# A change to a kernel

A Trainium2 kernel in raw Bass. Each change is traced through the code before it is run; then its result is given, and at the end why.

## The inputs

The reference program's inputs, by name, type and shape:

~~~text
x: float32 [100000, 128]
src: int32 [25000]
dst: int32 [25000]
edge_attr_50: float32 [25000, 50]
edge_weight: float32 [25000]
L0_gnn_W_n2m: float32 [128, 64]
L0_gnn_W_edge: float32 [50, 64]
L0_gnn_W_q: float32 [64, 64]
L0_gnn_b_q: float32 [64]
L0_gnn_W_k: float32 [64, 64]
L0_gnn_b_k: float32 [64]
L0_gnn_W_v: float32 [64, 64]
L0_gnn_b_v: float32 [64]
L0_gnn_W_e: float32 [64, 64]
L0_gnn_W_skip: float32 [64, 64]
L0_gnn_b_skip: float32 [64]
L0_gnn_W_beta: float32 [192, 1]
L0_gnn_W_m2n: float32 [64, 128]
L1_gnn_w1: float32 [128, 128]
L1_gnn_w2: float32 [128, 128]
L1_gnn_b: float32 [128]
~~~

## The kernel

This version passes the check below. Parts that the changes do not touch are left out, as marked.

~~~python
from contextlib import ExitStack
import concourse.bass as bass
from concourse import mybir
F32 = mybir.dt.float32
BF16 = mybir.dt.bfloat16
I32 = mybir.dt.int32
ALU = mybir.AluOpType
ACT = mybir.ActivationFunctionType
AX_X = mybir.AxisListType.X
P = 128
D = 128
DM = 64
R = 50
H = 4
C = DM // H
NJ = 4
GN = NJ * P
U = 4
EPS = 1e-5
TOP = 88.0
FAR = 1e38
NZ = 3
NP = 1
QSCALE = 1.0 / C ** 0.5
def wait(eng, sem, value):
    if not (isinstance(value, int) and value <= 0):
        eng.wait_ge(sem, value)
def live(k, lag, n):
    return not isinstance(k, int) or 0 <= k - lag < n
def back(k, u, it, lag):
    return k - lag, (u - lag) % U, it + (u - lag) // U
def uses(n, slot):
    return -(-(n - slot) // U)
def run_steps(eng, n, lag, step):
    first, whole = max(1, -(-lag // U)), (n - 1) // U
    for k in range(first * U):
        step(k, k % U, k // U)
    with eng.Fori(first, whole) as it:
        for u in range(U):
            step(it * U + u, u, it)
    for k in range(whole * U, n + lag):
        step(k, k % U, k // U)
def gnn_kernel(nc, x, xT, src, dst, ea, eaT, ew, w_n2mT, w_edgeT, w_q, b_q, w_k, b_k, w_v, b_v,
               w_e, w_skip, b_skip, w_beta, w_m2n, w_1, w_2, b_1, out):
    N = x.shape[0]
    E = src.shape[1]
    T = -(-E // (P * U)) * U
    EP = P * T
    G = -(-N // (GN * U)) * U
    assert G == T and G * GN - N < GN and EP - E < T
    VLAST = T - (EP - E)
    T2 = T // 2
    T4 = T // NJ
    h_tab = nc.dram_tensor("h_tab", (N, D), F32, kind="Internal").ap()
    hd_scr = nc.dram_tensor("hd_scr", (T2, P, 2 * D), F32, kind="Internal").ap()
    dst_tab = nc.dram_tensor("dst_s", (EP + 2, 1), I32, kind="Internal").ap()
    ea_s = nc.dram_tensor("ea_s", (EP, R), F32, kind="Internal").ap()
    ea_t = ea_s.rearrange("(p t) r -> p t r", p=P)
    eaT_s = nc.dram_tensor("eaT_s", (T2, R, 2 * P), F32, kind="Internal").ap()
    src_tab = nc.dram_tensor("src_s", (E, 1), I32, kind="Internal").ap()
    ew_tab = nc.dram_tensor("ew_s", (E, 1), F32, kind="Internal").ap()
    dst_s, src_s, ew_s = (tab.rearrange("n a -> a n") for tab in (dst_tab, src_tab, ew_tab))
    with ExitStack() as ctx:
        def sb(name, shape, dt=F32):
            return ctx.enter_context(nc.sbuf_tensor(name, shape, dt))
        def sem(name):
            return ctx.enter_context(nc.semaphore(name))
        pt = ctx.enter_context(nc.psum_tensor("pt", [P, 2, 512], F32))
        pk = ctx.enter_context(nc.psum_tensor("pk", [P, 2, 512], F32))
        pd = ctx.enter_context(nc.psum_tensor("pd", [P, 2, NJ, 256], F32))
        pd_bank = pd[:, :, :, :].rearrange("p s (b j) n -> p s b (j n)", b=2)
        big = sb("big", [P, D * (T + 1)])
        xT_two = big[:, :].rearrange("p (t n) -> p t n", t=T + 1)
# ... lines 74 to 78 left out
        def scan_part(first, n):
            return scan_buf[:, H * first:H * (first + n)].rearrange("p (h t) -> p h t", h=H)
# ... lines 81 to 104 left out
        hpre = sb("hpre", [P, U, GN])
        hout_own = sb("hout", [P, 2, GN])
        hout = [hout_own[:, 0, :], hout_own[:, 1, :],
                scan_buf[:, U * GN:(U + 1) * GN], scan_buf[:, (U + 1) * GN:(U + 2) * GN]]
        idx2 = sb("idx2", [P, U, 2], I32)
        em = sb("em", [P, 2, NJ])
        ep = sb("ep", [P, 2, NJ])
        beta = sb("beta", [P, 2, NJ])
        stats = sb("stats", [P, U, NJ // 2, 2, 3])
        lv = sb("lv", [P, U, NJ // 2, 2])
        rs = sb("rs", [P, U, NJ // 2, 2])
        nb = sb("nb", [P, U, NJ // 2, 2])
        def rs_of(ju, i):
            return rs[:, ju, i // 2, i % 2:i % 2 + 1]
        def nb_of(ju, i):
            return nb[:, ju, i // 2, i % 2:i % 2 + 1]
        def mean_of(ju, i):
            return stats[:, ju, i // 2, i % 2, 1:2]
        ident = sb("ident", [P, P])
        a_kv = sb("a_kv", [P, 2 * DM])
        a_q = sb("a_q", [P, DM])
        b_kvq = sb("b_kvq", [P, 3 * DM])
        w_sx = sb("w_sx", [P, 2 * D + 1])
        r_o = sb("r_o", [P, 2, 2 * D + 1])
        r_c = sb("r_c", [DM, D + 1])
        ones3 = sb("ones3", [P, P], BF16)
        bias3 = sb("bias3", [P, 3 * D + 1], BF16)
        w1_sb = sb("w1_sb", [P, D])
        w2_sb = sb("w2_sb", [P, D])
        bias_x2 = bias3[:, 0:D + 1].rearrange("p (a n) -> p a n", a=1).to_broadcast([P, 2, D + 1])
        bias_z4 = bias3[:, 2 * D + 1:3 * D + 1].rearrange("p (a n) -> p a n", a=1).to_broadcast([P, NJ, D])
        n2mT = hpre[0:DM, 0, 0:D]
        kvq_w = hpre[0:DM, 0, D:D + 3 * DM]
        e_w = hpre[0:DM, 0, 320:384]
        skip_w = hpre[0:DM, 0, 384:448]
        edgeT = hpre[0:DM, 0, 448:448 + R]
        m2n_w = hpre[0:DM, 1, 0:D]
# ... lines 142 to 156 left out
        CH = EP // 8
# ... lines 158 to 160 left out
        rank_i = alpha[:, 0, :].bitcast(I32)
        rank1_i = alpha[:, 3, :].bitcast(I32)
        drop = val[:, 1, 10, :]
        drop_p = val[:, 1, 11, 0:1]
        drop_row = val[0:1, 1, 12, 0:P]
        drop_i = val[0:1, 1, 13, 0:1].bitcast(I32)
        one_dst, one_src, one_ew = (q_sb[:, 0, i:i + 1] for i in range(3))
        sum_a = hpre[:, 0, 0:D]
        sum_b = hpre[:, 0, D:2 * D]
        keepT = hpre[:, 0, 2 * D:3 * D]
        cumT = hpre[:, 1, 0:P + 1]
        carm = sb("carm", [P, H])
        carn = sb("carn", [P, DM + H])
        S = {n: sem(n) for n in (
            "w_in", "pad_in", "edge_in", "edge_in2", "padded", "id0", "id1", "fills", "gp_fill", "wprod", "wcopy",
            "rows", "r_o", "rows_in", "dsteps", "issued", "drops", "drop_in", "checked", "ordered",
            "g_all", "g_iota", "g_rank", "ranked", "g_one", "g_ea", "g_out", "g_back", "g_turn",
            "t_a", "xsT_a", "kv_a", "q_a", "v_a", "pr_a", "al_a",
            "mm_d1", "cl_d1", "em_d1", "ep_d1", "be_d1", "pre_d1", "bn_d1", "lv_d1", "rs_d1", "nb_d1", "na_d1",
            "sc", "sc_pe", "sc_act", "sc_pool",
            "os_b1", "t_b1", "oT_b1", "mm_b1", "cl_b1", "em_b1", "xb_b1", "ep_b1", "be_b1", "pre_b1", "bn_b1",
            "lv_b1", "rs_b1", "h_b1", "na_b1",
            "agg_b2", "run_b2", "t_d2", "hT_d2", "mm_d2", "u_d2", "bn_d2", "lv_d2", "rs_d2", "out_d2", "na_d2",
            "ag_c", "t_c", "tc_c", "mm_c", "u_c", "bn_c", "lv_c", "rs_c", "z_c")}
        ring = {n: [sem(f"{n}{u}") for u in range(U)] for n in (
            "xs_in", "xd_in", "ea_in", "xg_in", "xgT_in", "h_st",
            "xl_in", "hd_st", "h_sc", "hs_in", "hg_in", "z_st", "hd_in", "z_sc")}
        last = T // U * 16
        n0 = N - GN
        def node0(g):
            return n0 if isinstance(g, int) and g == G - 1 else g * GN
        def rows_of(tab, g):
            b = node0(g)
            if isinstance(b, int):
                return tab[b:b + GN, :].rearrange("(p j) f -> p (j f)", j=NJ)
            return tab[bass.ds(b, GN), :].rearrange("(p j) f -> p (j f)", j=NJ)
        def store_group(eng, tab, st, j, ju):
            if isinstance(j, int) and j == G - 1:
                for q in range(U):
                    eng.wait_ge(ring[st][q], last - (16 if q == ju else 0))
            eng.dma_start(rows_of(tab, j), hout[ju]).then_inc(ring[st][ju], 16)
        block = ctx.enter_context(nc.Block())
        @block.sync
        def _(sp):
# ... lines 205 to 239 left out
            def step_a(k, u, it):
                if live(k, 0, T):
                    if u % 2 == 0:
                        wait(sp, S["kv_a"], k - 2)
                        sp.dma_start(pair[0:R, u // 2, :], eaT_s[k // 2, :, :] if isinstance(k, int)
                                     else eaT_s[bass.ds(it * 2 + u // 2, 1), :, :].rearrange("a r n -> (a r) n"))\
                            .then_inc(ring["ea_in"][u // 2], 16)
                    wait(sp, S["pre_d1"], k - U + 1)
                    sp.dma_start(xg[:, u, :], rows_of(x, k)).then_inc(ring["xg_in"][u], 16)
                    wait(sp, S["mm_d1"], k - U + 1)
                    sp.dma_start(xgT[:, u, :], xT[k, :, :] if isinstance(k, int)
                                 else xT[bass.ds(k, 1), :, :].rearrange("a p n -> (a p) n"))\
                        .then_inc(ring["xgT_in"][u], 16)
                if live(k, 5, T):
                    j, ju, _ = back(k, u, it, 5)
                    wait(sp, S["na_d1"], j + 1)
                    store_group(sp, h_tab, "h_st", j, ju)
            run_steps(sp, T, 5, step_a)
            sp.wait_ge(S["xsT_a"], T)
            sp.wait_ge(S["pre_d1"], G)
            def step_b1(k, u, it):
                if live(k, 0, T2):
# ... lines 262 to 273 left out
            def step_b2(k, u, it):
                if live(k, 0, G):
                    wait(sp, S["u_d2"], k - U + 1)
                    sp.dma_start(xg[:, u, :], rows_of(h_tab, k)).then_inc(ring["hg_in"][u], 16)
# ... lines 278 to 295 left out
        def _(gp):
# ... lines 297 to 302 left out
            with gp.If(unsorted > 0):
# ... lines 304 to 310 left out
                def send(t, last_row, seen):
# ... lines 312 to 324 left out
                    for tab, one, i, top in ((src_tab[:, :], one_src.bitcast(I32), 0, top_edge),
                                             (ew_tab[:, :], one_ew, 0, top_edge),
                                             (ea_s[:, :], ea_in[:, 0, :], 0, top_edge),
                                             (dst_tab[:, :], one_dst.bitcast(I32), 1, top_place)):
                        gp.indirect_dma_start(out=tab, in_=one, in_offset=None, bounds_check=top, oob_is_err=False,
                                              out_offset=bass.IndirectOffsetOnAxis(ap=idx2[:, 0, i:i + 1], axis=0))\
                            .then_inc(S["g_out"], 16)
# ... lines 332 to 339 left out
                gp.dma_start(ew_t[0:P - 1, :], ew_s[0:1, 0:(P - 1) * T].rearrange("a (p t) -> (a p) t", t=T))\
                    .then_inc(S["g_back"], 16)
                gp.dma_start(ew_t[P - 1:P, 0:VLAST], ew_s[0:1, (P - 1) * T:E]).then_inc(S["g_back"], 16)
                for i, shift in enumerate((1, 0, 2)):
                    gp.dma_start(d_int[i], dst_s[0:1, shift:shift + EP].rearrange("a (p t) -> (a p) t", t=T))\
                        .then_inc(S["g_back"], 16)
                with gp.Fori(0, T2) as q:
                    for i in range(2):
                        gp.dma_start(ea_in[:, 0, :], ea_t[:, bass.ds(q * 2 + i, 1), :].rearrange("p a r -> p (a r)"))\
                            .then_inc(S["g_turn"], 16)
                        gp.wait_ge(S["g_turn"], q * 64 + (32 * i + 16))
                        gp.dma_start(eaT_s[bass.ds(q, 1), :, i * P:(i + 1) * P].rearrange("a r p -> p (a r)"),
                                     ea_in[:, 0, :], allow_slow_non_contiguous=True).then_inc(S["g_turn"], 16)
                        gp.wait_ge(S["g_turn"], q * 64 + (32 * i + 32))
                gp.wait_ge(S["g_back"], 7 * 16)
            gp.sem_inc(S["ordered"], 1)
            gp.wait_ge(S["dsteps"], 1)
            top_row = gp.to_reg(N - 1)
            for k in range(T):
                u = k % U
                if k >= U:
                    gp.wait_ge(S["t_a"], k - U + 1)
                gp.indirect_dma_start(out=ring_a[:, u, :], out_offset=None, in_=x[:, :],
                                      in_offset=bass.IndirectOffsetOnAxis(ap=gidx[:, k, 0:1], axis=0))\
                    .then_inc(ring["xs_in"][u], 16)
                gp.indirect_dma_start(out=ring_b[:, u, :], out_offset=None, in_=x[:, :],
                                      in_offset=bass.IndirectOffsetOnAxis(ap=gidx[:, k, 1:2], axis=0))\
                    .then_inc(ring["xd_in"][u], 16)
            gp.wait_ge(S["sc_act"], 2)
            vh = val[:, H - 1, :, :]
            gp.tensor_tensor(vh, vh, alpha[:, H - 1, :].rearrange("p (a t) -> p a t", a=1).to_broadcast([P, C, T]),
                             ALU.mult).then_inc(S["sc_pool"], 1)
            for q in range(U):
                gp.wait_ge(ring["h_st"][q], last)
            for k in range(T2):
                u = k % U
                gp.wait_ge(S["h_b1"], k + 1)
                gp.wait_ge(S["na_b1"], k + 1)
                for i in range(2):
                    gp.indirect_dma_start(out=h_tab[:, :],
                                          out_offset=bass.IndirectOffsetOnAxis(ap=sidx[:, 2 * k + i:2 * k + i + 1], axis=0),
                                          in_=hd2[:, u, i * D:(i + 1) * D], in_offset=None, bounds_check=top_row,
                                          oob_is_err=False).then_inc(ring["h_sc"][u], 16)
            for q in range(U):
# ... lines 384 to 386 left out
            for k in range(T + 3):
                if k < T:
                    u = k % U
                    if k >= U:
                        gp.wait_ge(S["agg_b2"], k - U + 1)
                    gp.indirect_dma_start(out=ring_a[:, u, :], out_offset=None, in_=h_tab[:, :],
                                          in_offset=bass.IndirectOffsetOnAxis(ap=gidx[:, k, 0:1], axis=0))\
                        .then_inc(ring["hs_in"][u], 16)
                j = k - 3
                if j >= 0:
                    gp.wait_ge(ring["hs_in"][j % U], 16 * (j // U + 1))
                    gp.tensor_tensor(agg[:, j, :], ring_a[:, j % U, :], ew_t[:, j:j + 1].to_broadcast([P, D]),
                                     ALU.mult).then_inc(S["agg_b2"], 1)
            for q in range(U):
                gp.wait_ge(ring["z_st"][q], last)
                gp.wait_ge(ring["hs_in"][q], last)
            for k in range(T):
# ... lines 404 to 406 left out
                gp.indirect_dma_start(out=out[:, :],
                                      out_offset=bass.IndirectOffsetOnAxis(ap=sidx[:, k:k + 1], axis=0),
                                      in_=hout[q % U][:, i * D:(i + 1) * D], in_offset=None, bounds_check=top_row,
                                      oob_is_err=False).then_inc(ring["z_sc"][q % U], 16)
        @block.tensor
        def _(pe):
# ... lines 413 to 417 left out
            pe.matmul(pt[:, 1, 0:D + 1], wnsT, r_c[:, :], start=True, stop=True).then_inc(S["wprod"], 1)
            pe.matmul(pd[0:1, 0, 0, 0:D + 1], bskip, r_c[:, :], start=True, stop=True).then_inc(S["wprod"], 1)
            pe.wait_ge(S["wcopy"], 5)
            pe.wait_ge(S["rows_in"], 4 * 16)
            pe.wait_ge(S["id1"], 1)
            for k in range(T + 1):
# ... lines 424 to 435 left out
                if k < T:
# ... lines 437 to 444 left out
                    if k > 1:
                        pe.wait_ge(S["pre_d1"], k - 1)
                    for b in range(2):
                        pe.matmul(pd[:, u % 2, 2 * b:2 * b + 2, 0:D + 1], ones3[:, :], bias_x2,
                                  start=True, stop=False)
                        for j in (2 * b, 2 * b + 1):
                            mm = pe.matmul(pd[:, u % 2, j, 0:D + 1], xgT[:, u, j * P:(j + 1) * P], w_sx[:, 0:D + 1],
                                           start=False, stop=j % 2 == 1)
                    mm.then_inc(S["mm_d1"], 1)
            pe.wait_ge(S["sc"], 1)
            pe.transpose(pt[0:H, 0, 0:P], sum_a[:, 0:H], ident[:, :])
# ... lines 456 to 482 left out
            def step_b2(k, u, it):
# ... lines 484 to 489 left out
                if live(k, 1, G):
                    g, gu, _ = back(k, u, it, 1)
                    wait(pe, S["hT_d2"], g + 1)
                    wait(pe, S["u_d2"], g - 1)
                    pe.matmul(pk[:, gu % 2, :].rearrange("p (j f) -> p j f", j=NJ), ones3[:, :], bias_z4,
                              start=True, stop=False)
                    for j in range(NJ):
                        mm = pe.matmul(pk[:, gu % 2, j * D:(j + 1) * D], xgT[:, gu % 2, j * P:(j + 1) * P],
                                       w1_sb[:, :], start=False, stop=j == NJ - 1)
                    mm.then_inc(S["mm_d2"], 1)
# ... lines 500 to 526 left out
                        o = pk[:, j % 2, i * D:(i + 1) * D]
                        pe.matmul(o, xgT[:, j % 2, i * P:(i + 1) * P], w1_sb[:, :], start=False, stop=False)
                        mm = pe.matmul(o, xgT[:, 2 + j % 2, i * P:(i + 1) * P], w2_sb[:, :], start=False,
                                       stop=i == NJ - 1)
                    mm.then_inc(S["mm_c"], 1)
        def inv_std(act, spread, per, log_v, r, mv_sem, lv_sem, rs_sem, j):
            wait(act, mv_sem, j + 1)
            act.activation(log_v, spread, ACT.Ln, bias=eps_c[:, 0:1], scale=per).then_inc(lv_sem, 1)
            wait(act, lv_sem, j + 1)
            act.activation(r, log_v, ACT.Exp, scale=-0.5).then_inc(rs_sem, 1)
        def exp_minus(act, e, logit, cl_sem, em_sem, j):
            act.activation(e, logit, ACT.Relu, bias=top_c[:, 0:1]).then_inc(cl_sem, 1)
            wait(act, cl_sem, j + 1)
            act.activation(e, e, ACT.Exp, bias=top_c[:, 0:1], scale=-1.0).then_inc(em_sem, 1)
        eps_c = sb("eps_c", [P, 1])
        top_c = sb("top_c", [P, 1])
        @block.scalar
        def _(act):
            act.preload_act_table_set("natural_log_exp_and_others")
            act.wait_ge(S["wprod"], 1)
            act.activation(a_kv[:, :], pk[:, 0, 0:2 * DM], ACT.Copy)
            act.activation(a_q[:, :], pk[:, 0, 2 * DM:3 * DM], ACT.Copy)
            act.wait_ge(S["wprod"], 2)
            act.activation(b_kvq[0:R, 0:DM], pk[0:R, 1, 0:DM], ACT.Copy)
            act.activation(b_kvq[0:R, DM:2 * DM], pk[0:R, 1, 0:DM], ACT.Copy)
            act.wait_ge(S["wprod"], 3)
            act.activation(wnsT, pt[0:DM, 0, 0:P], ACT.Copy).then_inc(S["wcopy"], 1)
            act.wait_ge(S["wprod"], 4)
            act.activation(w_sx[:, 0:D + 1], pt[:, 1, 0:D + 1], ACT.Copy).then_inc(S["wcopy"], 1)
            act.wait_ge(S["id1"], 1)
            act.activation(w_sx[:, D + 1:2 * D + 1], ident[:, :], ACT.Copy).then_inc(S["wcopy"], 1)
            def scale_rows(ju, n, first=0):
                for i in range(first, n):
                    ins = act.activation(hout[ju][:, i * D:(i + 1) * D], hpre[:, ju, i * D:(i + 1) * D],
                                         ACT.Identity, bias=nb_of(ju, i), scale=rs_of(ju, i))
                return ins
            def step_a(k, u, it):
                if live(k, 1, T):
                    j, ju, _ = back(k, u, it, 1)
                    wait(act, S["kv_a"], j + 1)
                    wait(act, S["pr_a"], j - 1)
                    kv = pk[:, ju % 2, DM:2 * DM].rearrange("p (h c) -> p h c", h=H)
                    vo = val[:, :, :, j] if isinstance(j, int) else \
                        val[:, :, :, bass.ds(j, 1)].rearrange("p h c a -> p h (c a)")
                    act.activation(vo, kv, ACT.Copy).then_inc(S["v_a"], 1)
                    act.activation(q_sb[:, ju % 2, :], pk[:, ju % 2, 2 * DM:3 * DM], ACT.Copy).then_inc(S["q_a"], 1)
                if live(k, 0, T):
                    wait(act, S["t_a"], k + 1)
                    wait(act, S["kv_a"], k)
                    act.activation((xT_two[:, k:k + 2, :] if isinstance(k, int) else xT_two[:, bass.ds(k, 2), :])
                                   .rearrange("p a n -> p (a n)"), pt[:, u % 2, 0:2 * P], ACT.Copy)\
                        .then_inc(S["xsT_a"], 1)
                    wait(act, S["mm_d1"], k + 1)
                    wait(act, S["pre_d1"], k - 1)
                    exp_minus(act, em[:, u % 2, :], pd[:, u % 2, :, D], S["cl_d1"], S["em_d1"], k)
                if live(k, 3, T):
                    g, gu, itg = back(k, u, it, 3)
                    wait(act, S["nb_d1"], g + 1)
                    wait(act, ring["h_st"][gu], 16 * itg)
                    scale_rows(gu, NJ - 1)
                if live(k, 1, T):
                    wait(act, S["bn_d1"], j + 1)
                    act.activation(lv[:, ju, :, :], stats[:, ju, :, :, 2], ACT.Ln, bias=eps_c[:, 0:1], scale=1.0 / D)\
                        .then_inc(S["lv_d1"], 1)
                if live(k, 3, T):
                    scale_rows(gu, NJ, NJ - 1).then_inc(S["na_d1"], 1)
                if live(k, 1, T):
                    wait(act, S["lv_d1"], j + 1)
                    act.activation(rs[:, ju, :, :], lv[:, ju, :, :], ACT.Exp, scale=-0.5).then_inc(S["rs_d1"], 1)
            run_steps(act, T, 3, step_a)
            act.wait_ge(S["sc"], 3)
            act.activation(decay[:, :, :], decay[:, :, :], ACT.Exp).then_inc(S["sc_act"], 1)
            act.activation(alpha[:, :, :], alpha[:, :, :], ACT.Exp).then_inc(S["sc_act"], 1)
            def step_b1(k, u, it):
                if live(k, 0, T2):
                    wait(act, S["t_b1"], k + 1)
                    wait(act, S["mm_b1"], k - 1)
                    act.activation(ring_b[:, u % 2, :], pt[:, u % 2, 0:P], ACT.Copy).then_inc(S["oT_b1"], 1)
                if live(k, 1, T2):
                    j, ju, _ = back(k, u, it, 1)
                    wait(act, S["mm_b1"], j + 1)
                    wait(act, S["pre_b1"], j - 1)
                    exp_minus(act, em[:, ju % 2, 0:2], pd_bank[:, ju % 2, :, D], S["cl_b1"], S["em_b1"], j)
                    act.activation(pair[:, ju % 2, :].rearrange("p (i f) -> p i f", i=2),
                                   pd_bank[:, ju % 2, :, D + 1:2 * D + 1], ACT.Copy).then_inc(S["xb_b1"], 1)
                if live(k, 4, T2):
                    j, ju, itj = back(k, u, it, 4)
# ... lines 614 to 616 left out
                    for i in range(NP):
                        ins = act.activation(hd2[:, ju, i * D:(i + 1) * D], hpre[:, ju, i * D:(i + 1) * D],
                                             ACT.Identity, bias=nb_of(ju, i), scale=rs_of(ju, i))
                    ins.then_inc(S["na_b1"], 1)
                if live(k, 2, T2):
                    j, ju, _ = back(k, u, it, 2)
                    inv_std(act, stats[:, ju, 0, :, 2], 1.0 / D, lv[:, ju, 0, :], rs[:, ju, 0, :],
                            S["bn_b1"], S["lv_b1"], S["rs_b1"], j)
            run_steps(act, T2, 4, step_b1)
            act.wait_ge(S["sc"], 6)
            def step_b2(k, u, it):
# ... lines 628 to 631 left out
                if live(k, 4, G):
                    j, ju, itj = back(k, u, it, 4)
                    wait(act, S["out_d2"], j + 1)
                    wait(act, ring["z_st"][ju], 16 * itj)
                    scale_rows(ju, NZ).then_inc(S["na_d2"], 1)
                if live(k, 5, G):
                    j, ju, _ = back(k, u, it, 5)
                    wait(act, S["na_d2"], j + 1)
                    store_group(act, out, "z_st", j, ju)
                if live(k, 2, G):
                    j, ju, _ = back(k, u, it, 2)
                    inv_std(act, stats[:, ju, :, :, 2], 1.0 / D, lv[:, ju, :, :], rs[:, ju, :, :],
                            S["bn_d2"], S["lv_d2"], S["rs_d2"], j)
            run_steps(act, T, 5, step_b2)
            for k in range(T4 + 3):
# ... lines 647 to 653 left out
                if k >= 3:
                    j = k - 3
                    inv_std(act, stats[:, j % U, :, :, 2], 1.0 / D, lv[:, j % U, :, :], rs[:, j % U, :, :],
                            S["bn_c"], S["lv_c"], S["rs_c"], j)
        @block.vector
        def _(dve):
            chain = [0]
            s_ch = sem("chain")
            def link(ins):
                chain[0] += 1
                ins.then_inc(s_ch, 1)
                dve.wait_ge(s_ch, chain[0])
            dve.memset(b_kvq[:, :], 0.0)
            dve.memset(bias3[:, :], 0.0)
            dve.memset(brow, 0.0).then_inc(S["fills"], 1)
            dve.memset(pad_i[0:1, 0:P - 1], N)
            dve.memset(pad_i[0:1, P - 1:P], -1)
            dve.memset(zrows, 0.0).then_inc(S["padded"], 1)
            dve.memset(s_int, 0)
            dve.memset(ew_t[:, :], 0.0).then_inc(S["fills"], 1)
            dve.memset(eps_c[:, :], EPS)
            dve.memset(top_c[:, :], TOP)
            dve.memset(r_o[:, :, :], 0.0)
            dve.memset(pair[:, :, :], 1.0)
            dve.memset(ones3[:, :], 1.0)
            link(dve.memset(ones_t[:, :], 1.0))
            dve.wait_ge(S["w_in"], 16 * 16)
            dve.tensor_copy(r_c[:, 0:D], m2n_w)
            dve.tensor_copy(r_o[0:DM, 0, D + 1:2 * D + 1], m2n_w)
            dve.tensor_scalar(r_o[0:DM, 0, 0:D], m2n_w, -1.0, None, ALU.mult)
            dve.tensor_tensor(r_o[0:DM, 0, D:D + 1], beta_w[:, 0:1], beta_w[:, 2:3], ALU.add).then_inc(S["r_o"], 1)
            dve.tensor_tensor(r_c[:, D:D + 1], beta_w[:, 1:2], beta_w[:, 2:3], ALU.subtract).then_inc(S["wcopy"], 1)
            dve.wait_ge(S["wprod"], 5)
            link(dve.tensor_copy(brow[0:1, 0:D + 1], pd[0:1, 0, 0, 0:D + 1]))
            link(dve.tensor_copy(brow_b[0:1, 0, :], brow))
            link(dve.tensor_tensor(brow_r, brow, brow_b[0:1, 0, :], ALU.subtract))
            link(dve.tensor_copy(brow_b[0:1, 1, :], brow_r))
            link(dve.tensor_tensor(brow, brow_r, brow_b[0:1, 1, :], ALU.subtract))
            dve.tensor_copy(brow_b[0:1, 2, :], brow).then_inc(S["rows"], 1)
            dve.wait_ge(S["edge_in"], 7 * 16)
            link(dve.tensor_tensor(drop, d_int[0], d_int[1], ALU.is_lt))
# ... lines 695 to 699 left out
            with dve.If(unsorted > 0):
# ... lines 701 to 709 left out
                for c in range(EP // CH):
                    some = dst_all[:, c * CH:(c + 1) * CH]
                    with dve.Fori(0, T) as t:
                        own, me = d_f[0][:, bass.ds(t, 1)], eidx[:, bass.ds(t, 1)]
                        dve.tensor_scalar(hits, jrow, me, None, ALU.is_lt).then_inc(S["g_rank"], 1)
                        dve.wait_ge(S["g_rank"], t * 4 + (done + 1))
                        dve.scalar_tensor_tensor(out=hits, in0=some, scalar=own, in1=hits, op0=ALU.is_equal,
                                                 op1=ALU.mult).then_inc(S["g_rank"], 1)
                        dve.wait_ge(S["g_rank"], t * 4 + (done + 2))
                        dve.scalar_tensor_tensor(out=hits, in0=some, scalar=own, in1=hits, op0=ALU.is_lt,
                                                 op1=ALU.add).then_inc(S["g_rank"], 1)
                        dve.wait_ge(S["g_rank"], t * 4 + (done + 3))
                        dve.reduce_sum(part[:, bass.ds(t, 1)], hits, AX_X).then_inc(S["g_rank"], 1)
                        dve.wait_ge(S["g_rank"], t * 4 + (done + 4))
                    done += 4 * T
                    dve.tensor_tensor(rank, rank, part, ALU.add).then_inc(S["g_rank"], 1)
                    dve.tensor_scalar(eidx, eidx, -float(CH), None, ALU.add).then_inc(S["g_rank"], 1)
                    done += 2
                    dve.wait_ge(S["g_rank"], done)
                dve.tensor_copy(rank_i, rank).then_inc(S["g_rank"], 1)
                dve.wait_ge(S["g_rank"], done + 1)
                dve.tensor_scalar(rank1_i, rank, 1.0, None, ALU.add).then_inc(S["ranked"], 1)
            dve.wait_ge(S["ordered"], 1)
            for i in range(2):
                dve.tensor_copy(d_f[i], d_int[i])
            link(dve.tensor_copy(d_f[2], d_int[2]))
            dve.tensor_copy(gidx[:, :, 0], s_int)
            dve.tensor_scalar(clip, d_f[0], float(N - 1), None, ALU.min)
            dve.tensor_tensor(nend, d_f[0], d_f[2], ALU.is_equal)
            link(dve.tensor_tensor(same[:, :], d_f[0], d_f[1], ALU.is_equal))
            dve.tensor_copy(gidx[:, :, 1], clip)
            dve.tensor_scalar(far[:, :], same[:, :], -1.0, FAR, ALU.add, ALU.mult)
            link(dve.scalar_tensor_tensor(out=d_f[1], in0=nend, scalar=float(N), in1=d_f[0], op0=ALU.mult, op1=ALU.add))
            dve.tensor_copy(sidx[:, :], d_f[1])
            dve.tensor_tensor_scan(pfar[:, :], far[:, :], far[:, :], 0.0, ALU.min, ALU.min)\
                .then_inc(S["dsteps"], 1)
            dve.tensor_copy(em[:, 0, 0:1], ones_t[:, 0:1]).then_inc(S["wcopy"], 1)
            def pair_stats(ju, pairs):
                for i in range(pairs):
                    two = hpre[:, ju, 2 * i * D:2 * (i + 1) * D].rearrange("p (j f) -> p f j", j=2)
                    ins = dve.bn_stats(stats[:, ju, i, :, :].rearrange("p j s -> p (j s)"), two)
                return ins
            def neg_mean(ju, pairs):
                return dve.scalar_tensor_tensor(out=nb[:, ju, 0:pairs, :], in0=stats[:, ju, 0:pairs, :, 1],
                                                scalar=-1.0, in1=rs[:, ju, 0:pairs, :], op0=ALU.mult, op1=ALU.mult)
            def normalise(to, pieces, ju, n, first=0):
                for i in range(first, n):
                    ins = dve.tensor_scalar(to(i), pieces(i), mean_of(ju, i), rs_of(ju, i),
                                            ALU.subtract, ALU.mult)
                return ins
            def step_a(k, u, it):
                if live(k, 1, T):
                    j, ju, _ = back(k, u, it, 1)
                    wait(dve, S["q_a"], j + 1)
                    dve.scalar_tensor_tensor(out=prod[:, ju % 2, :], in0=pk[:, ju % 2, 0:DM], scalar=QSCALE,
                                             in1=q_sb[:, ju % 2, :], op0=ALU.mult, op1=ALU.mult).then_inc(S["pr_a"], 1)
                if live(k, 0, T):
                    wait(dve, S["em_d1"], k + 1)
                    dve.tensor_scalar(ep[:, u % 2, :], em[:, u % 2, :], 1.0, None, ALU.add).then_inc(S["ep_d1"], 1)
                if live(k, 1, T):
                    wait(dve, S["pr_a"], j + 1)
                    ao = alpha[:, :, j:j + 1] if isinstance(j, int) else alpha[:, :, bass.ds(j, 1)]
                    dve.reduce_sum(ao, prod[:, ju % 2, :].rearrange("p (h c) -> p h c", h=H), AX_X)\
                        .then_inc(S["al_a"], 1)
                if live(k, 0, T):
                    wait(dve, S["ep_d1"], k + 1)
                    dve.reciprocal(beta[:, u % 2, :], ep[:, u % 2, :]).then_inc(S["be_d1"], 1)
                if live(k, 0, T):
                    wait(dve, ring["xg_in"][u], 16 * (it + 1))
                    wait(dve, S["na_d1"], k - U + 1)
                    wait(dve, S["be_d1"], k + 1)
                    for i in range(NJ):
                        ins = dve.scalar_tensor_tensor(
                            out=hpre[:, u, i * D:(i + 1) * D], in0=pd[:, u % 2, i, 0:D],
                            scalar=beta[:, u % 2, i:i + 1], in1=xg[:, u, i * D:(i + 1) * D],
                            op0=ALU.mult, op1=ALU.add)
                    ins.then_inc(S["pre_d1"], 1)
                if live(k, 2, T):
                    g, gu, _ = back(k, u, it, 2)
                    wait(dve, S["rs_d1"], g + 1)
                    neg_mean(gu, NJ // 2).then_inc(S["nb_d1"], 1)
                if live(k, 0, T):
                    wait(dve, S["pre_d1"], k + 1)
                    pair_stats(u, NJ // 2).then_inc(S["bn_d1"], 1)
            run_steps(dve, T, 2, step_a)
            dve.wait_ge(S["v_a"], T)
            dve.wait_ge(S["na_d1"], T)
            dve.wait_ge(S["al_a"], T)
            for q in range(U):
                dve.wait_ge(ring["h_st"][q], last)
            for h in range(H):
                ins = dve.tensor_tensor_scan(rmax[:, h, 1:T + 1], far[:, :], alpha[:, h, :], -FAR, ALU.add, ALU.max)
            link(ins)
            dve.tensor_copy(sum_a[:, 0:H], rmax[:, :, T])
            dve.tensor_copy(sum_b[:, 0:H], pfar[:, T - 1:T].to_broadcast([P, H])).then_inc(S["sc"], 1)
            dve.wait_ge(S["sc_pe"], 1)
            dve.memset(cumT[0:H, 0:1], -FAR)
            link(dve.tensor_copy(keepT[0:H, :], pt[0:H, 0, P:2 * P]))
            dve.tensor_tensor_scan(cumT[0:H, 1:P + 1], keepT[0:H, :], pt[0:H, 0, 0:P], -FAR, ALU.add, ALU.max)\
                .then_inc(S["sc"], 1)
            dve.wait_ge(S["sc_pe"], 2)
            dve.tensor_copy(carm[:, :], pt[:, 1, 0:H])
            link(dve.tensor_copy(rmax[:, :, 0], pt[:, 1, 0:H]))
            for h in range(H):
                ins = dve.scalar_tensor_tensor(out=rmax[:, h, 1:T + 1], in0=pfar[:, :], scalar=carm[:, h:h + 1],
                                               in1=rmax[:, h, 1:T + 1], op0=ALU.add, op1=ALU.max)
            link(ins)
            dve.tensor_tensor(alpha[:, :, :], alpha[:, :, :], rmax[:, :, 1:T + 1], ALU.subtract)
            link(dve.tensor_tensor(decay[:, :, :], rmax[:, :, 0:T], rmax[:, :, 1:T + 1], ALU.subtract))
            dve.tensor_tensor(decay[:, :, :], decay[:, :, :],
                              far[:, :].rearrange("p (a t) -> p a t", a=1).to_broadcast([P, H, T]), ALU.add)\
                .then_inc(S["sc"], 1)
            dve.wait_ge(S["sc_act"], 1)
            for h in range(H):
                dve.tensor_tensor_scan(cdec[:, h, :], decay[:, h, :], ones_t[:, :], 1.0, ALU.mult, ALU.mult)
            dve.wait_ge(S["sc_act"], 2)
            for h in range(H):
                dve.tensor_tensor_scan(rden[:, h, :], decay[:, h, :], alpha[:, h, :], 0.0, ALU.mult, ALU.add)
            for h in range(H - 1):
                vh = val[:, h, :, :]
                ins = dve.tensor_tensor(vh, vh, alpha[:, h, :].rearrange("p (a t) -> p a t", a=1)
                                        .to_broadcast([P, C, T]), ALU.mult)
            link(ins)
            for h in range(H):
                if h == H - 1:
                    dve.wait_ge(S["sc_pool"], 1)
                for c in range(C):
                    ins = dve.tensor_tensor_scan(val[:, h, c, :], decay[:, h, :], val[:, h, c, :], 0.0, ALU.mult, ALU.add)
            link(ins)
            dve.tensor_copy(sum_a[:, 0:DM].rearrange("p (h c) -> p h c", h=H), val[:, :, :, T - 1])
# ... lines 840 to 846 left out
            dve.tensor_tensor_scan(cumT[0:DM + H, 1:P + 1], keepT[0:DM + H, :], pt[0:DM + H, 0, 0:P], 0.0,
                                   ALU.mult, ALU.add).then_inc(S["sc"], 1)
            dve.wait_ge(S["sc_pe"], 4)
            link(dve.tensor_copy(carn[:, :], pt[:, 1, 0:DM + H]))
            for h in range(H):
                ins = dve.scalar_tensor_tensor(out=rden[:, h, :], in0=cdec[:, h, :], scalar=carn[:, DM + h:DM + h + 1],
                                               in1=rden[:, h, :], op0=ALU.mult, op1=ALU.add)
            link(ins)
            dve.reciprocal(rden[:, :, :], rden[:, :, :])
            for h in range(H):
                for c in range(C):
                    ins = dve.scalar_tensor_tensor(out=val[:, h, c, :], in0=cdec[:, h, :],
                                                   scalar=carn[:, h * C + c:h * C + c + 1], in1=val[:, h, c, :],
                                                   op0=ALU.mult, op1=ALU.add)
            link(ins)
            for h in range(H):
                vh = val[:, h, :, :]
                ins = dve.tensor_tensor(vh, vh, rden[:, h, :].rearrange("p (a t) -> p a t", a=1)
                                        .to_broadcast([P, C, T]), ALU.mult)
            ins.then_inc(S["sc"], 1)
            dve.wait_ge(S["sc"], 6)
            def step_b1(k, u, it):
# ... lines 869 to 873 left out
                if live(k, 2, T2):
# ... lines 875 to 878 left out
                    wait(dve, S["ep_b1"], j + 1)
                    dve.reciprocal(beta[:, ju % 2, 0:2], ep[:, ju % 2, 0:2]).then_inc(S["be_b1"], 1)
                    wait(dve, S["xb_b1"], j + 1)
                    wait(dve, S["h_b1"], j - U + 2)
# ... lines 883 to 903 left out
            def step_b2(k, u, it):
# ... lines 905 to 916 left out
                if live(k, 1, G):
# ... lines 918 to 922 left out
                    dve.scalar_tensor_tensor(out=hpre[:, ju, :], in0=pk[:, ju % 2, :], scalar=0.0,
                                             in1=xg[:, ju, :], op0=ALU.max, op1=ALU.add).then_inc(S["u_d2"], 1)
                if live(k, 3, G):
                    g, gu, itg = back(k, u, it, 3)
                    wait(dve, S["rs_d2"], g + 1)
                    neg_mean(gu, NJ // 2)
                    wait(dve, ring["z_st"][gu], 16 * itg)
                    normalise(lambda i: hout[gu][:, i * D:(i + 1) * D],
                              lambda i: hpre[:, gu, i * D:(i + 1) * D], gu, NJ, NZ).then_inc(S["out_d2"], 1)
                if live(k, 1, G):
                    wait(dve, S["u_d2"], j + 1)
# ... lines 934 to 946 left out
            for k in range(T4 + 3):
# ... lines 948 to 954 left out
                if 0 <= j < T4:
# ... lines 956 to 959 left out
                    dve.scalar_tensor_tensor(out=hpre[:, j % U, :], in0=pk[:, j % 2, :], scalar=0.0,
                                             in1=xg[:, j % U, :], op0=ALU.max, op1=ALU.add).then_inc(S["u_c"], 1)
                if g >= 0:
                    dve.wait_ge(S["rs_c"], g + 1)
# ... lines 964 to 972 left out
_OUT = ((100000, 128), "float32")
def kernel(**inputs):
# ... lines 975 to 1000 left out
    args = {k: nc.dram_tensor(f"in_{k}", v.shape, _mybir.dt.from_np(v.dtype), kind="ExternalInput").ap()
            for k, v in arrays.items()}
    out = nc.dram_tensor("out_z", _OUT[0], _mybir.dt.from_np(_np.dtype(_OUT[1])), kind="ExternalOutput").ap()
# ... lines 1004 to 1007 left out
~~~

## The check

Each version is built for the chip and then run in the instruction-level simulator with its race detector on. The run must end, and the outputs must be finite and agree with the reference within bounds. A version can fail by a data race, a semaphore race, a deadlock, NaN or inf, wrong values, a read of memory that it has not written, or a refusal by the build. The simulator fills memory that was never written with NaN and refuses most reads of bytes that still belong to an earlier tile.

## Change 1, to the kernel above

~~~diff
--- before.py
+++ after.py
@@ -22,6 +22,7 @@
 NZ = 3
 NP = 1
 QSCALE = 1.0 / C ** 0.5
+ROOT_D = D ** 0.5
 def wait(eng, sem, value):
     if not (isinstance(value, int) and value <= 0):
         eng.wait_ge(sem, value)
@@ -120,6 +121,7 @@
             return nb[:, ju, i // 2, i % 2:i % 2 + 1]
         def mean_of(ju, i):
             return stats[:, ju, i // 2, i % 2, 1:2]
+        half_c = sb("half_c", [P, 2, 2])
         ident = sb("ident", [P, P])
         a_kv = sb("a_kv", [P, 2 * DM])
         a_q = sb("a_q", [P, DM])
@@ -176,7 +178,7 @@
             "rows", "r_o", "rows_in", "dsteps", "issued", "drops", "drop_in", "checked", "ordered",
             "g_all", "g_iota", "g_rank", "ranked", "g_one", "g_ea", "g_out", "g_back", "g_turn",
             "t_a", "xsT_a", "kv_a", "q_a", "v_a", "pr_a", "al_a",
-            "mm_d1", "cl_d1", "em_d1", "ep_d1", "be_d1", "pre_d1", "bn_d1", "lv_d1", "rs_d1", "nb_d1", "na_d1",
+            "mm_d1", "em_d1", "be_d1", "pre_d1", "bn_d1", "lv_d1", "nb_d1", "na_d1",
             "sc", "sc_pe", "sc_act", "sc_pool",
             "os_b1", "t_b1", "oT_b1", "mm_b1", "cl_b1", "em_b1", "xb_b1", "ep_b1", "be_b1", "pre_b1", "bn_b1",
             "lv_b1", "rs_b1", "h_b1", "na_b1",
@@ -355,7 +357,14 @@
             gp.sem_inc(S["ordered"], 1)
             gp.wait_ge(S["dsteps"], 1)
             top_row = gp.to_reg(N - 1)
-            for k in range(T):
+            for k in range(T + U):
+                if k >= U:
+                    j = k - U
+                    gp.wait_ge(S["bn_d1"], j + 1)
+                    gp.tensor_tensor(lv[:, j % U, :, :], rs[:, j % U, :, :], half_c[:, :, :], ALU.pow)\
+                        .then_inc(S["lv_d1"], 1)
+                if k >= T:
+                    continue
                 u = k % U
                 if k >= U:
                     gp.wait_ge(S["t_a"], k - U + 1)
@@ -542,7 +551,7 @@
         top_c = sb("top_c", [P, 1])
         @block.scalar
         def _(act):
-            act.preload_act_table_set("natural_log_exp_and_others")
+            act.preload_act_table_set("exp_and_others")
             act.wait_ge(S["wprod"], 1)
             act.activation(a_kv[:, :], pk[:, 0, 0:2 * DM], ACT.Copy)
             act.activation(a_q[:, :], pk[:, 0, 2 * DM:3 * DM], ACT.Copy)
@@ -578,21 +587,12 @@
                         .then_inc(S["xsT_a"], 1)
                     wait(act, S["mm_d1"], k + 1)
                     wait(act, S["pre_d1"], k - 1)
-                    exp_minus(act, em[:, u % 2, :], pd[:, u % 2, :, D], S["cl_d1"], S["em_d1"], k)
+                    act.activation(em[:, u % 2, :], pd[:, u % 2, :, D], ACT.Tanh, scale=0.5).then_inc(S["em_d1"], 1)
                 if live(k, 3, T):
                     g, gu, itg = back(k, u, it, 3)
                     wait(act, S["nb_d1"], g + 1)
                     wait(act, ring["h_st"][gu], 16 * itg)
-                    scale_rows(gu, NJ - 1)
-                if live(k, 1, T):
-                    wait(act, S["bn_d1"], j + 1)
-                    act.activation(lv[:, ju, :, :], stats[:, ju, :, :, 2], ACT.Ln, bias=eps_c[:, 0:1], scale=1.0 / D)\
-                        .then_inc(S["lv_d1"], 1)
-                if live(k, 3, T):
-                    scale_rows(gu, NJ, NJ - 1).then_inc(S["na_d1"], 1)
-                if live(k, 1, T):
-                    wait(act, S["lv_d1"], j + 1)
-                    act.activation(rs[:, ju, :, :], lv[:, ju, :, :], ACT.Exp, scale=-0.5).then_inc(S["rs_d1"], 1)
+                    scale_rows(gu, NJ).then_inc(S["na_d1"], 1)
             run_steps(act, T, 3, step_a)
             act.wait_ge(S["sc"], 3)
             act.activation(decay[:, :, :], decay[:, :, :], ACT.Exp).then_inc(S["sc_act"], 1)
@@ -673,6 +673,7 @@
             dve.memset(ew_t[:, :], 0.0).then_inc(S["fills"], 1)
             dve.memset(eps_c[:, :], EPS)
             dve.memset(top_c[:, :], TOP)
+            dve.memset(half_c[:, :, :], -0.5)
             dve.memset(r_o[:, :, :], 0.0)
             dve.memset(pair[:, :, :], 1.0)
             dve.memset(ones3[:, :], 1.0)
@@ -765,15 +766,13 @@
                                              in1=q_sb[:, ju % 2, :], op0=ALU.mult, op1=ALU.mult).then_inc(S["pr_a"], 1)
                 if live(k, 0, T):
                     wait(dve, S["em_d1"], k + 1)
-                    dve.tensor_scalar(ep[:, u % 2, :], em[:, u % 2, :], 1.0, None, ALU.add).then_inc(S["ep_d1"], 1)
+                    dve.tensor_scalar(beta[:, u % 2, :], em[:, u % 2, :], 0.5, 0.5, ALU.mult, ALU.add)\
+                        .then_inc(S["be_d1"], 1)
                 if live(k, 1, T):
                     wait(dve, S["pr_a"], j + 1)
                     ao = alpha[:, :, j:j + 1] if isinstance(j, int) else alpha[:, :, bass.ds(j, 1)]
                     dve.reduce_sum(ao, prod[:, ju % 2, :].rearrange("p (h c) -> p h c", h=H), AX_X)\
                         .then_inc(S["al_a"], 1)
-                if live(k, 0, T):
-                    wait(dve, S["ep_d1"], k + 1)
-                    dve.reciprocal(beta[:, u % 2, :], ep[:, u % 2, :]).then_inc(S["be_d1"], 1)
                 if live(k, 0, T):
                     wait(dve, ring["xg_in"][u], 16 * (it + 1))
                     wait(dve, S["na_d1"], k - U + 1)
@@ -786,8 +785,10 @@
                     ins.then_inc(S["pre_d1"], 1)
                 if live(k, 2, T):
                     g, gu, _ = back(k, u, it, 2)
-                    wait(dve, S["rs_d1"], g + 1)
-                    neg_mean(gu, NJ // 2).then_inc(S["nb_d1"], 1)
+                    wait(dve, S["lv_d1"], g + 1)
+                    dve.tensor_scalar(rs[:, gu, :, :], lv[:, gu, :, :], ROOT_D, None, ALU.mult)
+                    dve.scalar_tensor_tensor(out=nb[:, gu, :, :], in0=stats[:, gu, :, :, 1], scalar=-ROOT_D,
+                                             in1=lv[:, gu, :, :], op0=ALU.mult, op1=ALU.mult).then_inc(S["nb_d1"], 1)
                 if live(k, 0, T):
                     wait(dve, S["pre_d1"], k + 1)
                     pair_stats(u, NJ // 2).then_inc(S["bn_d1"], 1)
~~~

### Trace

1. The diff, in its order.
- `ROOT_D = D ** 0.5`, a Python constant of about 11.314.
- `half_c`, a new SBUF tensor [P, 2, 2] fp32, 16 bytes a partition.
- Semaphores `cl_d1`, `ep_d1` and `rs_d1` leave the list S.
- Pool: the gather loop grows to `range(T + U)`. From k = 4 it waits on `bn_d1` and writes `lv[:, j % U]` from `rs[:, j % U]` and `half_c` with `ALU.pow`, incrementing `lv_d1`.
- Scalar: the preloaded table set becomes `exp_and_others`.
- Scalar phase a: `exp_minus` becomes one Tanh into `em`. The Ln and Exp on `lv` and `rs` go. The two `scale_rows` calls merge.
- Vector: `half_c` gets a memset of -0.5.
- Vector phase a: `beta` now comes from `em` in one instruction; the reciprocal on `ep` goes.
- Vector phase a: after `lv_d1`, `rs = lv * ROOT_D` and `nb = -ROOT_D * mean * lv`.

2. Removed semaphores. The printed users of `cl_d1` and `ep_d1` were the `exp_minus` call, the add and the reciprocal, all replaced. `rs_d1` was incremented by Scalar's Exp and waited on before `neg_mean`; both are gone. The bodies of `step_b1` and `step_b2` are partly left out, but their printed parts use `_b1` and `_d2` names.

3. The gate. Does `beta` keep its value? Before, the Relu and Exp pair gave exp(-z), then 1 / (1 + exp(-z)). Now it is 0.5 * tanh(z / 2) + 0.5, which is the same function. The `em` slot is u % 2: Scalar at trip k waits `wait(act, S["pre_d1"], k - 1)`, and Vector read the old slot's `em` at trip k - 2 before the `be_d1` wait that precedes `pre_d1`. At k = 2 that wait is `pre_d1 >= 1`, after the trip 0 read. `beta` is written and read on Vector, with `wait(dve, S["be_d1"], k + 1)` between. The slot reuse is guarded.

4. The table set. The Trainium skill's ScalarE page lists tanh with exp in `exp_and_others`, so phase a's functions are covered. Phase b1 still calls `inv_std`, which uses Ln. The same page says that a back-end pass places a load before every activation that needs one. How the preload interacts with that later Ln is not shown in printed lines, so nothing is laid on it.

5. `half_c` on Pool. The memset stands on Vector before the first `link`, and `gp.wait_ge(S["dsteps"], 1)` follows the later Vector instruction `tensor_tensor_scan(pfar...)` and the many linked waits before it. Pool therefore reads written bytes, all SBUF, with matching [P, 2, 2] shapes. Pool touches no PSUM here.

6. Can the new waits on Pool stop the gathers? With U = 4:
- k = 0 to 3: gathers only, no `bn_d1` wait.
- k = 4: j = 0, needs `bn_d1 >= 1`, from Vector trip 0. Vector trip 0 needs `em_d1 >= 1`, from Scalar trip 0, and `mm_d1 >= 1`, from PE trip 0, whose gather is already issued.
- Vector trip 2: needs `lv_d1 >= 1`, from Pool trip 4, which needs only `bn_d1 >= 1`.
- Middle, Vector trip k: needs `lv_d1 >= k - 1`, from Pool trip k + 2. Pool trip k + 1 before it needs `t_a >= k - 2`, below Vector's position.
- End: Pool runs to k = T + 3, so j reaches T - 1 and `lv_d1` reaches T. Vector's last wait at g = T - 1 is `lv_d1 >= T`. The counts meet.
- Scalar trip k waits `nb_d1 >= k - 2`, which Vector increments at trip k - 1, before it needs `em_d1` of trip k + 1.
No cycle is found in the printed waits.

7. Slot reuse of `lv`. At j = 4 Pool rewrites `lv[:, 0]`. Vector read slot 0 for g = 0 in trip 2, and Pool waits for `bn_d1 >= 5`, incremented in Vector trip 4 after that read. Ordered.

8. Slot reuse of `rs` and `nb`. Vector writes slot 0 for g = 4 in trip 6. Scalar read it for g = 0 in `scale_rows`, which increments `na_d1`; Vector trip 4 already waited `na_d1 >= 1`. Scalar starts only after `nb_d1`, carried by the Vector instruction directly behind the `rs` write; VectorE is described as strict FIFO. Nothing closes wrongly here.

9. What does the pow read? The formula wanted is (var + eps) ** -0.5. With `lv` multiplied by sqrt(D) afterwards, the base should be M2 + D * EPS, M2 being `stats[..., 2]`. The pow's base is `rs[:, j % U, :, :]`. Who puts M2 + D * EPS into `rs` before `bn_d1`?
- Vector trip 0 runs `pair_stats(u, NJ // 2).then_inc(S["bn_d1"], 1)`. Its printed body writes only `stats[:, ju, i, :, :]`.
- Scalar's old reader of `stats[:, ju, :, :, 2]` is deleted. In phase a no printed line reads index 2 any longer.
- The only phase a writer of `rs` is `dve.tensor_scalar(rs[:, gu, :, :], lv[:, gu, :, :], ROOT_D, ...)`, which waits for `lv_d1`, the pow's own result.
So the variance never enters, and `rs` depends on itself through `lv`.

10. Trip by trip. For j = 0 Pool is released by `bn_d1 >= 1` and reads `rs[:, 0]`. Vector's write to `rs[:, 0]` comes only after `lv_d1 >= 1`, after this read. The same holds for j = 1, 2, 3 in slots 1, 2, 3. No printed memset covers `rs`: the printed ones name `eps_c`, `top_c`, `half_c`, `r_o`, `pair`, `ones3` and others. `rs` is its own tensor, `sb("rs", [P, U, NJ // 2, 2])`. A hidden setup line could only matter if it filled `rs`, and the passing code never needed that, since Scalar wrote it each trip.

11. Consequence. The bytes are the NaN fill, so pow gives NaN in `lv`, then `rs`, `nb`, `hout`, and `h_tab`. From j = 4 on the base is the previous slot value, NaN again. Even with some finite fill, the scale would be unrelated to the variance and the values wrong.

12. Weighing. The read of unwritten `rs` by Pool at its first pow is certain on every schedule and comes before any store of the phase. NaN in `lv` is its direct product, so the report may be worded as NaN rather than as an unwritten read. A refusal of `ALU.pow` on Pool by the build is possible, but the Trainium skill does not say. The forecast is a failure by a read of never-written memory.

Verdict before the run: it reads memory that it has not written, or goes out of bounds (chance of passing: 3 in 100).

### Result

The version read memory that it had not written, or went out of bounds.

~~~text
RuntimeError: Attempt to read data for sbuf tensor rs (id: 33) accessed memory that's uninitialized
~~~

## Trying a fix

Steps 9 and 10 found it: tensor `rs` in the message is the pow's base, unwritten when `bn_d1` releases Pool. Vector must write `stats[..., 2] + D * EPS` into `rs[:, u]` before `bn_d1`, behind a wait on `bn_stats`; doing it there keeps the pow unchanged.

~~~diff
--- before.py
+++ after.py
@@ -179,5 +179,5 @@
             "g_all", "g_iota", "g_rank", "ranked", "g_one", "g_ea", "g_out", "g_back", "g_turn",
             "t_a", "xsT_a", "kv_a", "q_a", "v_a", "pr_a", "al_a",
-            "mm_d1", "em_d1", "be_d1", "pre_d1", "bn_d1", "lv_d1", "nb_d1", "na_d1",
+            "mm_d1", "em_d1", "be_d1", "pre_d1", "bn_d1", "rs_d1", "lv_d1", "nb_d1", "na_d1",
             "sc", "sc_pe", "sc_act", "sc_pool",
             "os_b1", "t_b1", "oT_b1", "mm_b1", "cl_b1", "em_b1", "xb_b1", "ep_b1", "be_b1", "pre_b1", "bn_b1",
@@ -792,5 +792,8 @@
                 if live(k, 0, T):
                     wait(dve, S["pre_d1"], k + 1)
-                    pair_stats(u, NJ // 2).then_inc(S["bn_d1"], 1)
+                    pair_stats(u, NJ // 2).then_inc(S["rs_d1"], 1)
+                    wait(dve, S["rs_d1"], k + 1)
+                    dve.tensor_scalar(rs[:, u, :, :], stats[:, u, :, :, 2], D * EPS, None, ALU.add)\
+                        .then_inc(S["bn_d1"], 1)
             run_steps(dve, T, 2, step_a)
             dve.wait_ge(S["v_a"], T)
~~~

Each pow now reads the M2 sum written in its own trip. When Vector refills a slot, it has already waited for `lv_d1` and `na_d1` of that slot's previous group, so Pool and Scalar have finished reading. `rs_d1` rises once a trip and is waited on by its own engine, so no cycle arises. The remaining risks are Pool's pow result and the later Ln after the changed preload; both look smaller than the fault closed. Chance of passing: 87 in 100.

The patched version passed the check.

The patched version passed, so with the base written into `rs`, the pow on Pool and the later Ln both get through the check; it was not run on a chip. The patch cures the fault and keeps the whole change. The cause's "must write" is too strong: Pool could form the base itself, with a wait before its pow.

## Why change 1 failed

The deciding rule, no read of unwritten bytes, is the check's. Before the change, Scalar's Exp wrote `rs` and incremented `rs_d1`, and Vector waited for `rs_d1` before `neg_mean`. Scalar's own `scale_rows` came later still, behind `nb_d1`.

A chip would be harmed too (not run): the variance never enters the pow, so the scale applied to the rows stored in `h_tab` would come from whatever `rs` held.

The trace in hindsight. The verdict before the run was right. Step 9 decided it by asking who fills `rs` before `bn_d1`, and step 10 fixed the order of the first read and the first write. Both hold.

The first result settles the doubt in step 12 about the wording: the checker reports the unwritten read, not NaN. The run stopped at that read, so the NaN that step 11 carries into `lv` and on to `h_tab` did not arise in it. Step 10 rested partly on the guess that no left-out line fills `rs`; the message shows that the bytes read were unwritten. The patched version keeps `ALU.pow` on Pool and passes, which settles the possible refusal by the build. It takes M2 + D * EPS as the base, as step 9 asked.

To carry over. When an instruction is added, moved or given other buffers, find for each operand that it reads a writer whose completion is ordered before that read. A writer that waits for the instruction's own result cannot serve its first read.
